# A change to a kernel

A Trainium2 kernel in raw Bass. Each change is traced through the code before it is run; then its result is given, and at the end why.

## The inputs

From the reference program:

~~~python
kernel_name = 'mk_early_fusion_d2_tok_img256_r4_3bea68'
~~~

The reference program's inputs, by name, type and shape:

~~~text
x: float32 [8, 3, 128, 128]
txt: float32 [8, 128, 64]
L0_tok_Wp: float32 [768, 64]
L0_tok_bp: float32 [64]
L0_tok_W1: float32 [2, 64]
L0_tok_b1: float32 [64]
L0_tok_W2: float32 [64, 64]
L0_tok_b2: float32 [64]
L0_attn_W_alpha: float32 [64, 64]
L0_attn_W_beta: float32 [64, 64]
L0_attn_W_unary: float32 [64, 64]
L0_attn_b_unary: float32 [64]
L0_attn_W_r: float32 [64, 64]
L0_ffn_ln1_w: float32 [64]
L0_ffn_ln2_w: float32 [64]
L0_ffn_wq: float32 [64, 64]
L0_ffn_wk: float32 [32, 64]
L0_ffn_wv: float32 [32, 64]
L0_ffn_wo: float32 [64, 64]
L0_ffn_router_w: float32 [8, 64]
L0_ffn_w1: float32 [8, 170, 64]
L0_ffn_w2: float32 [8, 64, 170]
L0_ffn_w3: float32 [8, 170, 64]
L1_attn_Wt: float32 [64, 32]
L1_attn_Wx: float32 [32, 64]
L1_attn_bh: float32 [32]
L1_attn_Wa: float32 [32, 1]
L1_attn_ba: float32 [1]
L1_ffn_Wr: float32 [64, 8]
L1_ffn_br: float32 [8]
L1_ffn_W1: float32 [8, 64, 128]
L1_ffn_b1: float32 [8, 128]
L1_ffn_W2: float32 [8, 128, 64]
L1_ffn_b2: float32 [8, 64]
L1_ffn_gamma: float32 [64]
L1_ffn_beta: float32 [64]
~~~

## The kernel

This version passes the check below. Parts that the changes do not touch are left out, as marked.

~~~python
from contextlib import ExitStack
import numpy as np
import concourse.bass as bass
from concourse import mybir
ALU = mybir.AluOpType
ACT = mybir.ActivationFunctionType
F32 = mybir.dt.float32
BF16 = mybir.dt.bfloat16
X = mybir.AxisListType.X
B = 8
CH, HW, PS = 3, 128, 16
NPS = HW // PS
NPATCH = NPS * NPS
TXT = 128
N = NPATCH + TXT
D = 64
P = N // 2
NT = 2 * B
TOK = B * N
KC = CH * PS * PS // 128
PAIRS = B // 2
CW = 2 * N
NH, NKV, HD = 4, 2, 16
NE, HID = 8, 170
HALL = NE * HID
MT = -(-HALL // 128)
MPAD = MT * 128
U = 32
IB = 128 // U
NCH = P // IB
RND = 8
FE = 128
CAP = float(-(-TOK * 5 // (4 * 8)))
NEG = -1e30
# ... lines 35 to 41 stand in the diff
ROOT = {}
_at = 0
for _name, _n in (("z1", PAIRS), ("xn", PAIRS), ("z2", 1), ("xr", PAIRS), ("z3", PAIRS), ("z4", PAIRS), ("y", PAIRS)):
    ROOT[_name] = _at
    _at += _n
W64 = {}
# ... lines 48 to 54 stand in the diff
NW64 = _at
# ... lines 56 to 74 stand in the diff
            "gmm",
            "z1", "zT_mm", "zT", "gv_mm", "v_sb", "zv_mm", "zv", "p_mm", "p_sb", "lo_mm", "hz1", "h1",
            "xn", "z2", "xT_mm", "xT", "v_mm", "vall", "qk_mm", "rope_cs", "keys", "s_mm", "nmax", "mT_mm", "mT",
            "st_mm", "p_exp", "p_sel", "sq", "mx0", "y_mm", "y_rec", "y_sb", "pr_mm", "x2",
            "xr", "rT_mm", "rT", "lg_mm", "lg_max", "lg_exp", "wp3", "wT_mm", "wT", "up0_mm", "u3", "up1_mm", "up_mm", "silu", "bw", "hh",
            "dn_mm", "ym", "ymT_mm", "h2",
# ... lines 81 to 87 stand in the diff
        eyes = sb("eyes", [128, NEYE])
        xP = sb("xP", [128, KC, B * NPATCH])
        wpT = sb("wpT", [128, KC, D])
        t66 = sb("t66", [D + 2, D])
        t3 = sb("t3", [3, D + NPATCH])
        hid = sb("hid", [D + 2, NPATCH])
        idb = sb("idb", [128, 128], BF16)
        sel = sb("sel", [128, MPAD], BF16)
        GT = sb("GT", [D, D])
        GC = sb("GC", [128, 2 * D])
        def w(name, lo=0, hi=None):
            at, n = W64[name]
            return w64[:, at + lo:at + (n if hi is None else hi)]
        def c(name):
            at, n = C128[name]
            return c128[:, at:at + n]
        ident = eyes[:, 0:128]
        H = sb("H", [P, NT, D])
        Z = sb("Z", [P, NT, D])
        Y = sb("Y", [P, NT, D])
# ... lines 108 to 116 left out
        dg = sb("dg", [P, NT])
        TA = sb("TA", [128, TOK])
# ... lines 119 to 122 left out
        Vall = sb("Vall", [P, NT, NKV, 2 * HD])
        mT = sb("mT", [128, B, N])
        mx = sb("mx", [P, B, 2, 128])
        SP_ = sb("SP_", [128, 2, 2, NH, 3 * P])
        mask = sb("mask", [P, P], BF16)
# ... lines 128 to 130 left out
        ones = sb("ones", [128, 128])
# ... lines 132 to 142 left out
        qp = sb("qp", [P, 2, B, 3, U], BF16)
        qr = sb("qr", [P, NT, U])
        kb = xP[0:3 * U, 0:3, :].rearrange("p k n -> p (k n)")
        khi = xP[0:3 * U, 3:5, :].rearrange("p k n -> p (k n)").bitcast(BF16)[:, 0:TOK]
        RH = sb("RH", [3 * U + 6, B, 2, N], BF16)
        LQ_ = sb("LQ_", [128, B, NCH, 128], BF16)
        LQ = LQ_[0:3 * U + 6]
        TH = SP_[:, :, :, :, :].rearrange("p a b c d -> p (a b c d)")[:, 0:12 * CW].rearrange("p (s j n) -> p s j n", s=4, j=3)
        AL = mT[:, 0:2, :]
        ast = sb("ast", [128, 2, 4])
        PT2 = mT[0:P, 2:4, :]
# ... lines 154 to 170 stand in the diff
            for x in dims:
                n *= x
            v = ps[0:rows, i, 0:n]
            if len(dims) == 2:
                v = v.rearrange("p (a b) -> p a b", a=dims[0])
            if len(dims) == 3:
                v = v.rearrange("p (a b c) -> p a b c", a=dims[0], b=dims[1])
            return v
        chosen = bank(7, P, 4, NT * NE).rearrange("p k (t e) -> p k t e", t=NT)
        pr, oh = chosen[:, 0], chosen[:, 1:4]
        total = bank(2, P, NT)
        def mm(out_, lhsT, rhs, start=True, stop=True, **k):
            return nc.tensor.matmul(out_, lhsT, rhs, start=start, stop=stop, **k)
        def bc(ap, n):
            return ap.unsqueeze(2).to_broadcast([ap.shape[0], ap.shape[1], n])
        def after(eng, name, n):
            if not isinstance(n, int) or n > 0:
                eng.wait_ge(S[name], n)
        block = ctx.enter_context(nc.Block())
        @block.sync
        def _(sp):
            for k in range(0, KC, 2):
                sp.dma_start(xP[:, k, :], patches[:, k, :]).then_inc(S["ld_x0"], 16)
            sp.dma_start(eyes[:, :], eye_d).then_inc(S["ld_eye"], 16)
            sp.dma_start(H[NPATCH:P, 0:NT:2, :], txt[:, 0:P - NPATCH, :].rearrange("b p d -> p b d")
                         ).then_inc(S["ld_txt"], 16)
            sp.dma_start(H[:, 1:NT:2, :], txt[:, P - NPATCH:TXT, :].rearrange("b p d -> p b d")
                         ).then_inc(S["ld_txt"], 16)
            sp.dma_start(c128[:, :], c128_d).then_inc(S["ld_c"], 16)
# ... lines 200 to 205 stand in the diff
                for half in range(2):
                    sp.dma_start(qrows[half, images].rearrange("b a p u -> p (b a) u"),
                                 qp[:, half, images, :, :].rearrange("p b a u -> p (b a) u")).then_inc(S["st_q"], 16)
                sp.wait_ge(S["st_q"], 32 * (c0 + 1))
                for b in range(2 * c0, 2 * c0 + 2):
                    for half in range(2):
                        row = 3 * U + 3 * half
                        sp.dma_start(LQ[row:row + 3, b, :, :].rearrange("o c q -> o (c q)"),
                                     qrows[half, b].rearrange("a p u -> a (p u)")).then_inc(S[f"ld_q{c0}"], 16)
            for g in range(PAIRS):
                if g < PAIRS - 1:
                    sp.wait_ge(S["y_out"], g + 1)
                else:
                    sp.wait_ge(S["y_last"], 1)
                for i in range(2):
                    sp.dma_start(out[2 * g:2 * g + 2, i * P:(i + 1) * P, :].rearrange("b p d -> p b d"),
                                 Y[:, 4 * g + i:4 * g + 4:2, :]).then_inc(S["st_out"], 16)
            sp.wait_ge(S["st_out"], 32 * PAIRS)
        @block.gpsimd
        def _(pool):
            pool.dma_start(idb[:, :], idb_d).then_inc(S["ld_b"], 16)
            pool.dma_start(sel[:, :], sel_d).then_inc(S["ld_b"], 16)
            pool.dma_start(mask[:, :], mask_d).then_inc(S["ld_b"], 16)
            pool.dma_start(RH[3 * U:3 * U + 6, :, :, :], hot_d).then_inc(S["ld_hot"], 16)
# ... lines 230 to 245 left out
            nc.gpsimd.tensor_tensor(HZ[:, :, :], H[:, :, :], Z[:, :, :], ALU.add).then_inc(S["hz1"], 1)
# ... lines 247 to 273 left out
            def with_beta(t, n):
                nc.gpsimd.tensor_tensor(H[:, t, :], H[:, t, :], c("beta")[0:P].unsqueeze(1).to_broadcast([P, n, D]),
                                        ALU.add).then_inc(S["hb"], 1)
            pool.wait_ge(S["z5"], PAIRS - 1)
            with_beta(slice(0, NT - 4), NT - 4)
            inv_root("z4", PAIRS - 1, rstd)
            pool.wait_ge(S["z5"], PAIRS)
            with_beta(slice(NT - 4, NT), 4)
            pool.wait_ge(S["hb"], 2)
            def last_sum(g):
# ... lines 284 to 286 left out
                nc.gpsimd.tensor_tensor(Y[:, t, :], Y[:, t, :], bc(rstd[:, t], D), ALU.mult).then_inc(S["y_unit"], 1)
                pool.wait_ge(S["y_unit"], g + 1)
                nc.gpsimd.tensor_tensor(Y[:, t, :], Y[:, t, :], H[:, t, :], ALU.add).then_inc(S["y_out"], 1)
# ... lines 290 to 294 left out
        def _(act):
            act.dma_start(wpT[:, :, :], wpatch).then_inc(S["ld_tok"], 16)
            act.dma_start(t66[:, :], tok66).then_inc(S["ld_tok"], 16)
            act.dma_start(t3[:, :], tok3).then_inc(S["ld_tok"], 16)
            for k in range(1, KC, 2):
                act.dma_start(xP[:, k, :], patches[:, k, :]).then_inc(S["ld_x1"], 16)
            act.dma_start(w64[:, :], w64_d).then_inc(S["ld_w64"], 16)
# ... lines 302 to 304 left out
            nc.scalar.copy(embS[:, :], bank(4, 128, B * NPATCH)).then_inc(S["emb"], 1)
# ... lines 306 to 309 left out
            nc.scalar.copy(GT[:, :], bank(3, D, D)).then_inc(S["gc_ready"], 1)
            def feature_major(dst, done, ready):
                for g in range(PAIRS):
                    act.wait_ge(done, g + 1)
                    nc.scalar.copy(dst[0:D, g * CW:(g + 1) * CW], bank(g, D, CW)).then_inc(ready, 1)
            def rows_in(q):
                act.wait_ge(S["zT_mm"], q + 1)
                nc.scalar.copy(TA[0:D, q * CW:(q + 1) * CW], bank(q, D, CW)).then_inc(S["zT"], 1)
            def values_in(q):
                act.wait_ge(S["gv_mm"], q + 1)
                nc.scalar.copy(V[:, 4 * q:4 * q + 4, :], bank(4 + q, P, 4, 2 * D)[:, :, D:2 * D]).then_inc(S["v_sb"], 1)
            def sums_in(half):
                act.wait_ge(S["zv_mm"], half + 1)
                nc.scalar.copy(ZV[:, 4 * D * half:4 * D * (half + 1)], bank(half, D, 4 * D)).then_inc(S["zv"], 1)
            def products_in(half):
                act.wait_ge(S["p_mm"], half + 1)
                nc.scalar.copy(PB[0:D, 4 * half:4 * half + 4, :], bank(2 + half, D, 4, D)).then_inc(S["p_sb"], 1)
# ... lines 327 to 338 left out
            for g in range(PAIRS):
                act.wait_ge(S["xT_mm"], g + 1)
                nc.scalar.copy(TB[0:D, g * CW:(g + 1) * CW], bank(XB[g], D, CW)).then_inc(S["xT"], 1)
            act.wait_ge(S["v_mm"], 1)
            nc.scalar.copy(Vall[:, :, :, 0:HD].rearrange("p t k e -> p (t k) e"), bank(4, P, NT * NKV, HD)).then_inc(S["vall"], 1)
            for g in range(PAIRS):
                act.wait_ge(S["mT_mm"], g + 1)
                nc.scalar.copy(mT[:, 2 * g:2 * g + 2, :].rearrange("p b n -> p (b n)"), bank(4 + g, 128, CW)).then_inc(S["mT"], 1)
# ... lines 347 to 359 left out
            for g in range(PAIRS):
                act.wait_ge(S["rT_mm"], g + 1)
                nc.scalar.copy(TA[:, g * CW:(g + 1) * CW], bank(g, 128, CW)).then_inc(S["rT"], 1)
            act.wait_ge(S["lg_max"], 1)
            nc.scalar.activation(pr, lg[:, :, :], ACT.Exp).then_inc(S["lg_exp"], 1)
            def silu_of(g, m):
                rows = min(128, HALL - 128 * m)
# ... lines 367 to 369 left out
            for m in range(MT):
                if m == EARLY:
                    act.wait_ge(S["wT_mm"], 1)
                    nc.scalar.copy(wT[:, :].rearrange("p (a b) -> p a b", a=2),
                                   ps[:, 5:7, :].bitcast(BF16)[:, :, 0:TOK // 2]).then_inc(S["wT"], 1)
                act.wait_ge(S["up0_mm"], m + 1)
                silu_of(0, m)
                if m < POOLED:
                    act.wait_ge(S["silu"], m + 1)
                    nc.scalar.copy(bw[:, m % 2, :], ps[:, 3 * (m % 2) + 1, 0:CW]).then_inc(S["u3"], 1)
            def silus(g):
                for m in range(MT):
                    act.wait_ge(S["up1_mm"], (g - 1) * MT + (m + 1))
# ... lines 383 to 389 left out
            def out_ready(g):
                act.wait_ge(S["dn_mm"], g * MT + MT)
                nc.scalar.copy(ym[:, :], bank(6, 128, N)).then_inc(S["ym"], 1)
            def attention_rows(c0):
                act.wait_ge(S["aT_mm"], c0 + 1)
                nc.scalar.copy(TB[0:D, c0 * CW:(c0 + 1) * CW], bank(7, D, CW)).then_inc(S["aT"], 1)
            def biased_keys(c0):
                act.wait_ge(S["k_mm"], c0 + 1)
                nc.scalar.activation(kb[:, c0 * CW:(c0 + 1) * CW], bank(7, 3 * U, CW), ACT.Identity,
                                     bias=c("bh")[0:3 * U]).then_inc(S["kb"], 1)
# ... lines 400 to 402 left out
            def softmax_exp(b):
                act.wait_ge(S["amax"], b + 1)
                nc.scalar.activation(AL, AL, ACT.Exp).then_inc(S["aexp"], 1)
            def tanhs(b):
                for r in range(RND):
                    act.wait_ge(S["bld_mm"], b * RND + (r + 1))
# ... lines 409 to 414 left out
                        biased_keys(2 + b // 2)
                    if r == 3 and b > 0:
                        softmax_exp(b - 1)
            for b in range(B):
                tanhs(b)
            def last_features(g):
                act.wait_ge(S["fT_mm"], g + 1)
                nc.scalar.copy(TA[:, g * CW:(g + 1) * CW], bank(FT[g], 128, CW)).then_inc(S["fT"], 1)
            last_features(0)
# ... lines 424 to 455 stand in the diff
            def link(ins, base=0):
                count[0] += 1
                ins.then_inc(S["dve"], 1)
                dve.wait_ge(S["dve"], base + count[0])
            V_ = nc.vector
            def marked(ins):
                count[0] += 1
                ins.then_inc(S["dve"], 1)
                return count[0]
            def seen(n):
                dve.wait_ge(S["dve"], n)
# ... lines 467 to 474 left out
            def variance(g):
                t = slice(4 * g, 4 * g + 4)
                V_.tensor_scalar(rstd[:, t], mv[:, t, 1], 1e-5, None, ALU.add).then_inc(S["var"], 1)
# ... lines 478 to 482 left out
            def norm(src, dst, name, chunks=range(PAIRS)):
                ready = None
                for g in chunks:
                    n_stats = stats(src, g)
                    if ready is not None:
                        dve.wait_ge(S["rstd"], ROOT[name] + ready + 1)
                        standard(src, dst, rstd, ready).then_inc(S[name], 1)
# ... lines 490 to 494 left out
                standard(src, dst, rstd, ready).then_inc(S[name], 1)
# ... lines 496 to 498 left out
            dve.wait_ge(S["ld_txt"], 32)
# ... lines 500 to 506 left out
            for g in range(PAIRS + 1):
# ... lines 508 to 512 left out
                if g:
                    seen(n_centred[g - 1])
                    dve.wait_ge(S["rstd"], ROOT["z1"] + g)
                    scaled(Z, rstd, g - 1).then_inc(S["z1"], 1)
# ... lines 517 to 532 left out
            dve.wait_ge(S["ld_w64"], 16)
# ... lines 534 to 536 left out
            V_.tensor_scalar(w64[:, r0:w31], w64[:, r0:w31], w("ln2"), None, ALU.mult).then_inc(S["lnw_ready"], 1)
            def attended(q):
# ... lines 539 to 542 left out
                V_.scalar_tensor_tensor(H[:, t, :], Y[:, t, :], 1.0 / N, HZ[:, t, :], ALU.mult, ALU.add).then_inc(S["h1"], 1)
# ... lines 544 to 548 left out
            def second_stats(g):
# ... lines 550 to 552 left out
                V_.tensor_scalar(r2[:, t], mv[:, t, 1], 1.0 + 1e-6, 1e-11, ALU.mult, ALU.add).then_inc(S["var"], 1)
                if g == PAIRS - 1:
                    V_.tensor_scalar(rstd[:, :], mv[:, :, 1], 1e-5, None, ALU.add).then_inc(S["var"], 1)
# ... lines 556 to 584 left out
            for b in range(B):
# ... lines 586 to 588 left out
                V_.tensor_reduce(head_columns(b, 1), ps[0:P, bk:bk + NH, P:3 * P], axis=X, op=ALU.max).then_inc(S["nmax"], 1)
            dve.wait_ge(S["rstd"], ROOT["z2"] + 1)
            V_.tensor_tensor(Z[:, :, :], Z[:, :, :], bc(rstd[:, :], D), ALU.mult).then_inc(S["z2"], 1)
# ... lines 592 to 641 left out
            def unweighted(m):
                rows = min(128, HALL - 128 * m)
# ... lines 644 to 646 left out
            rank = c("rank")[0:P].unsqueeze(1).to_broadcast([P, NT, NE])
# ... lines 648 to 684 left out
            def weighted_0(m):
                rows = min(128, HALL - 128 * m)
# ... lines 687 to 730 left out
            def gated(g):
                for m in range(MT):
                    rows = min(128, HALL - 128 * m)
                    bk = 3 * (m % 2)
                    if m == 0:
                        dve.wait_ge(S["hh"], g * MT)
                    dve.wait_ge(S["silu"], g * MT + (m + 1))
                    V_.tensor_tensor(bw[0:rows, m % 2, :], silu[0:rows, m % 2, :], ps[0:rows, bk + 1, 0:CW],
                                     ALU.mult).then_inc(S["bw"], 1)
                    dve.wait_ge(S["bw"], g * MT + (m + 1))
                    dve.wait_ge(S["up_mm"], g * MT + (m + 1))
# ... lines 742 to 758 left out
                    if m == 10:
                        seen(n_mean)
                        dve.wait_ge(S["rstd"], ROOT["z3"] + g)
                        scaled(Z, rstd, g - 1).then_inc(S["z3"], 1)
            dve.wait_ge(S["bw"], MT)
# ... lines 764 to 771 left out
            def shift_rows(b):
                dve.wait_ge(S["al_mm"], (b + 1) * RND // 2)
                link(V_.tensor_reduce(ast[:, :, 0], bank(6, 128, 2, N), axis=X, op=ALU.max))
                link(V_.tensor_scalar(ast[:, :, 1], ast[:, :, 0], c("ba"), None, ALU.add))
                for k in range(2):
                    last = V_.tensor_scalar(AL[:, k, :], bank(6, 128, 2, N)[:, k, :], c("ba"), ast[:, k, 1:2],
                                            ALU.add, ALU.subtract)
                last.then_inc(S["amax"], 1)
            def divide_rows(b):
# ... lines 781 to 783 left out
                V_.tensor_tensor(AL, AL, bc(ast[:, :, 3], N), ALU.mult).then_inc(S["pn"], 1)
            def key_rows(b):
                dve.wait_ge(S["pt2_mm"], b + 1)
                rows = bank(7, P, 2, 256)
# ... lines 788 to 793 left out
            def add_context(b):
                dve.wait_ge(S["c_mm"], b + 1)
                V_.tensor_tensor(H[:, 2 * b:2 * b + 2, :], bank(7, P, 2, D), H[:, 2 * b:2 * b + 2, :],
                                 ALU.add).then_inc(S["h3"], 1)
            def feature_sums(g):
                dve.wait_ge(S["fT"], g + 1)
# ... lines 800 to 808 left out
            def ffn_input(g):
# ... lines 810 to 812 left out
                V_.tensor_tensor(XR[:, t, :, :], Y[:, t, :].unsqueeze(2).to_broadcast([P, 4, 2, D]),
                                 bc(rstd[:, t], D).unsqueeze(2).to_broadcast([P, 4, 2, D]), ALU.mult).then_inc(S["z4"], 1)
                V_.tensor_tensor(Z[:, t, :], Y[:, t, :], bc(rstd[:, t], D), ALU.mult).then_inc(S["z5"], 1)
# ... lines 816 to 841 left out
            V_.tensor_scalar(ms[0:D, :], ms[0:D, :], 1.0 / N, None, ALU.mult).then_inc(S["msum"], 1)
            dve.wait_ge(S["rl_mm"], 1)
            link(V_.tensor_reduce(rs[:, 0:1], bank(7, B, NE), axis=X, op=ALU.max))
            V_.tensor_scalar(rt[:, 0, :], bank(7, B, NE), rs[:, 0:1], None, ALU.subtract).then_inc(S["rl_max"], 1)
            dve.wait_ge(S["rl_exp"], 1)
            link(V_.reciprocal(rs[:, 1:2], rs[:, 1:2]))
            V_.tensor_scalar(rt[:, 2, :], rt[:, 1, :], rs[:, 1:2], None, ALU.mult).then_inc(S["wd"], 1)
            dve.wait_ge(S["ld_mm"], 1)
            link(V_.tensor_scalar(rt[:, 5, :], bank(6, B, NE), float(N), None, ALU.mult))
            link(V_.reciprocal(rt[:, 5, :], rt[:, 5, :]))
            link(V_.tensor_scalar(rt[:, 5, :], rt[:, 5, :], CAP, 1.0, ALU.mult, ALU.min))
            link(V_.tensor_tensor(rt[:, 2, :], rt[:, 2, :], rt[:, 5, :], ALU.mult))
            link(V_.tensor_reduce(rs[:, 2:3], rt[:, 2, :], axis=X, op=ALU.max))
            V_.tensor_scalar(rt[:, 3, :], rt[:, 2, :], rs[:, 2:3], None, ALU.subtract).then_inc(S["r2max"], 1)
# ... lines 856 to 907 stand in the diff
                variance(g)
                for t in range(4 * g, 4 * g + 4):
                    last = V_.scalar_tensor_tensor(Y[:, t, :], Y[:, t, :], mv[:, t, 0:1], c("gamma")[0:P],
                                                   ALU.subtract, ALU.mult)
                last.then_inc(S["y_mean"], 1)
            dve.wait_ge(S["hb"], 2)
            dve.wait_ge(S["y_mean"], PAIRS)
            dve.wait_ge(S["rstd"], ROOT["y"] + PAIRS)
            for t in range(NT - 4, NT):
                last = V_.scalar_tensor_tensor(Y[:, t, :], Y[:, t, :], rstd[:, t:t + 1], H[:, t, :], ALU.mult, ALU.add)
            last.then_inc(S["y_last"], 1)
        @block.tensor
        def _(pe):
            pe.wait_ge(S["ld_tok"], 48)
            mm(bank(0, D, NPATCH), t3[:, 0:D], t3[:, D:]).then_inc(S["hid_mm"], 1)
            pe.wait_ge(S["ld_x0"], 16 * (KC // 2))
            pe.wait_ge(S["ld_x1"], 16 * (KC // 2))
            pe.wait_ge(S["hid"], 1)
            pe.wait_ge(S["filled"], 1)
            for k in range(KC):
                low = D * (k % 2)
                mm(ps[low:low + D, 4, 0:B * NPATCH], wpT[:, k, :], xP[:, k, :], start=(k < 2), stop=(k == KC - 1),
                   skip_group_check=True)
            mm(ps[0:D, 4, 0:B * NPATCH].rearrange("p (b n) -> p b n", b=B), t66[:, :],
               hid[:, :].unsqueeze(1).to_broadcast([D + 2, B, NPATCH]), start=False, stop=True,
               skip_group_check=True).then_inc(S["emb_mm"], 1)
            pe.wait_ge(S["emb"], 1)
            pe.wait_ge(S["ld_eye"], 16)
# ... lines 936 to 938 left out
            pe.wait_ge(S["ld_w64"], 16)
            mm(bank(1, D, D), w("Wa")[0:D], w("Wb")[0:D])
            mm(bank(2, D + 1, D), w("Wu")[0:D], w("WrT")[0:D])
            mm(bank(3, D, D), w("Wb")[0:D], w("Wa")[0:D]).then_inc(S["gmm"], 1)
            pe.wait_ge(S["ld_c"], 16)
# ... lines 944 to 949 left out
            def keep_busy(n, bk=7):
                for _ in range(n):
                    mm(bank(bk, 128, 512), idb[:, :], idb[:, :].unsqueeze(1).to_broadcast([128, 4, 128]))
# ... lines 953 to 966 left out
            def through_weights(half):
                pe.wait_ge(S["zv"], half + 1)
                mm(bank(2 + half, D, 4 * D), GT[:, :], ZV[:, 4 * D * half:4 * D * (half + 1)]).then_inc(S["p_mm"], 1)
# ... lines 970 to 975 left out
            pe.wait_ge(S["ld_b"], 48)
# ... lines 977 to 1023 left out
            def scores(b):
# ... lines 1025 to 1027 left out
                for t in range(2):
                    for h in range(NH):
                        rows, a = slice(32 * h, 32 * h + 32), (2 * b + t) * P
# ... lines 1031 to 1054 left out
            def key_scores(b):
# ... lines 1056 to 1060 left out
                for part in range(2):
                    for k in range(2):
                        for h in range(NH):
                            rows = slice(32 * h, 32 * h + 32)
                            dst = ps[0:P, h, 2 * k * P:(2 * k + 2 - k) * P]
# ... lines 1066 to 1071 left out
            def weigh(b):
                pe.wait_ge(S["p_sel"], b + 1)
                after(pe, "x2", b - 3)
                for v in range(2):
                    for k in range(2):
                        for h in range(NH):
                            weights = Vall[:, 2 * b + k, h // 2, :] if v == 0 else ones[0:P, 0:32]
                            last = mm(ps[32 * h:32 * h + 32, 4 + b % 4, v * N + k * P:(v + 1) * N], weights,
                                      PT[:, b % 2, h, 2 * k * P:(2 * k + 2 - k) * P], start=(v == 0 and k == 0), stop=(k == 1),
                                      skip_group_check=True)
# ... lines 1082 to 1122 left out
            def up(g, m):
                rows = min(128, HALL - 128 * m)
# ... lines 1125 to 1133 left out
            def spread_weights(g, m):
                rows = min(128, HALL - 128 * m)
# ... lines 1136 to 1138 left out
            def down(g, m):
                rows = min(128, HALL - 128 * m)
# ... lines 1141 to 1143 left out
                w2 = c("w2").rearrange("p (m d) -> p m d", m=MT)[0:rows, m, :]
# ... lines 1145 to 1153 left out
            for m in range(MT):
                if m == 1:
                    pe.wait_ge(S["lg_max"], 1)
                if m == EARLY:
                    pe.wait_ge(S["wp3"], 1)
                    pe.wait_ge(S["ld_b"], 48)
                    for t in range(NT):
                        dst = ps[:, 5 + t // 8, :].bitcast(BF16)[:, (t % 8) * P:(t % 8 + 1) * P]
# ... lines 1162 to 1173 left out
            def attention_input(c0):
                pe.wait_ge(S["z3"], c0 + 1)
# ... lines 1176 to 1178 left out
            def attention_keys(c0):
                pe.wait_ge(S["aT"], c0 + 1)
                mm(bank(7, 3 * U, CW), w("wx"), TB[:, c0 * CW:(c0 + 1) * CW]).then_inc(S["k_mm"], 1)
            def attention_products(c0):
                pe.wait_ge(S["kb"], c0 + 1)
# ... lines 1184 to 1215 left out
            pe.wait_ge(S["ld_hot"], 16)
            pe.wait_ge(S["ld_rep"], 16 * B)
            was = c("was").rearrange("p (r u) -> p r u", r=RND)
# ... lines 1219 to 1225 left out
            def contract(b, r):
                pe.wait_ge(S["tanh"], b * RND + (r + 2))
# ... lines 1228 to 1286 left out
                            pe.wait_ge(S["aT"], PAIRS)
                        if b == 3:
                            pe.wait_ge(S["kb"], PAIRS)
                        keys_first(b - 1)
            for b in range(B):
                image(b)
            def last_transposes(g):
                pe.wait_ge(S["z4"], g + 1)
                for t in range(4):
# ... lines 1296 to 1380 stand in the diff
            L1_attn_Wx, L1_attn_bh, L1_attn_Wa, L1_attn_ba, L1_ffn_Wr, L1_ffn_br, L1_ffn_W1, L1_ffn_b1,
            L1_ffn_W2, L1_ffn_b2, L1_ffn_gamma, L1_ffn_beta):
    f = np.float32
    a = np.asarray
    def zeros(*s):
        return np.zeros(s, f)
    xp = a(x).reshape(B, CH, NPS, PS, NPS, PS).transpose(1, 3, 5, 0, 2, 4).reshape(KC, 128, B * NPATCH)
    d = {"patches": xp.transpose(1, 0, 2), "wpatch": a(L0_tok_Wp).reshape(KC, 128, D).transpose(1, 0, 2),
         "txt": a(txt)}
    wq, wk = a(L0_ffn_wq), a(L0_ffn_wk)
    def heads(wt, per, halves):
        o = zeros(D, 128)
        for h in range(NH):
            rows = wt[(h // per) * HD:(h // per + 1) * HD]
            for n, swap in enumerate(halves):
                at = 32 * h + n * HD
                o[:, at:at + HD] = (np.concatenate([rows[HD // 2:], rows[:HD // 2]]) if swap else rows).T
        return o
    def rows128(top, below=None):
        o = zeros(128, top.shape[1])
        o[:D] = top
        if below is not None:
            o[D:D + len(below)] = below
# ... lines 1404 to 1418 stand in the diff
    xy = np.stack([gx.ravel(), gy.ravel(), np.full(NPATCH, NPS - 1)]).astype(f) / f(NPS - 1)
    d["tok3"] = np.concatenate([np.concatenate([a(L0_tok_W1), a(L0_tok_b1)[None]]), xy], 1)
    inv = 1.0 / 10000.0 ** (np.arange(0, HD, 2, dtype=f) / HD)
    ang = np.outer(np.concatenate([inv, inv]).astype(f), np.arange(N, dtype=f)).astype(f)
    half = 2 * NH
    cos = np.tile(np.cos(ang), (half, 1))
    sin = np.tile(np.sin(ang) * np.where(np.arange(HD) < HD // 2, -1, 1)[:, None], (half, 1))
    first = (np.arange(128) % 32 < HD)[:, None]
    i = np.arange(P)
    d["mask"] = np.where(i[None] > i[:, None], NEG, 0).astype(f)
    wo = zeros(128, D)
    for h in range(NH):
        wo[32 * h:32 * h + HD] = a(L0_ffn_wo).T[HD * h:HD * (h + 1)]
    w2 = zeros(MPAD, D)
    w2[:HALL] = a(L0_ffn_w2).transpose(0, 2, 1).reshape(HALL, D)
    was = zeros(IB, U, RND, IB * RND)
    for r in range(RND):
        for q in range(IB):
            was[q, :, r, IB * r + q] = a(L1_attn_Wa)[:, 0]
    d["eye"] = np.concatenate([np.eye(128, dtype=f), np.tile(np.eye(D, dtype=f), (2, 1))], 1)
    cc = {"qtab": np.where(first, cos, sin), "cos": cos, "sin": sin,
          "neg": np.broadcast_to(np.where(np.arange(128) % 32 == 0, -1, 0)[:, None], (128, P)),
# ... lines 1441 to 1448 stand in the diff
    owner[:HALL] = np.arange(HALL) // HID
    sel = zeros(128, MPAD)
    for at in (0, 64):
        sel[at:at + 3 * NE] = np.concatenate([owner[None] == np.arange(NE)[:, None]] * 3)
    d["sel"] = sel
    halves = (np.tile(np.eye(U), (3, IB * NCH)) * 0x3F80).astype(np.uint16)
    d["rep"] = halves.view(f)
    hot = np.zeros((2, 3, B, 2, N), f)
    hot[0, :, :, 0], hot[1, :, :, 1] = 1, 1
    d["hot"] = hot.reshape(6, B, 2, N)
    return {k: np.ascontiguousarray(v) for k, v in d.items()}
def kernel(**inputs):
# ... lines 1461 to 1465 left out
    for name in _ARGS:
        arrays[f"in_{name}_dram"] = d[name]
        args.append(nc.dram_tensor(f"in_{name}_dram", d[name].shape, mybir.dt.from_np(d[name].dtype),
                                   kind="ExternalInput").ap())
    args.append(nc.dram_tensor("out_dram", (B, N, D), F32, kind="ExternalOutput").ap())
# ... lines 1471 to 1473 left out
~~~

## The check

Each version is built for the chip and then run in the instruction-level simulator with its race detector on. The run must end, and the outputs must be finite and agree with the reference within bounds. A version can fail by a data race, a semaphore race, a deadlock, NaN or inf, wrong values, a read of memory that it has not written, or a refusal by the build. The simulator fills memory that was never written with NaN and refuses most reads of bytes that still belong to an earlier tile.

## Change 1, to the kernel above

~~~diff
--- before.py
+++ after.py
@@ -35,7 +35,6 @@
 EARLY = 7
 POOLED = 6
 FT = (3, 4, 5, 6)
-EAGER = 8
 QK = (5, 0)
 XB = (0, 1, 3, 3)
 FILLS = 13
@@ -48,7 +47,7 @@
 _at = 0
 for _name, _n in (("Wa", D), ("Wb", D), ("Wu", D + 1), ("WrT", D), ("ln1", 1),
                   ("q", 128), ("k", 128), ("ks", 128), ("v", NKV * HD),
-                  ("rw", NE), ("w13", HALL), ("e1", NE // 2 * FE), ("ln2", 1),
+                  ("rw", NE), ("w13", HALL), ("ln2", 1),
                   ("wt", U), ("wx", 3 * U), ("wr", NE)):
     W64[_name] = (_at, _n)
     _at += _n
@@ -56,19 +55,20 @@
 C128 = {}
 _at = 0
 for _name, _n in (("qtab", N), ("cos", N), ("sin", N), ("neg", P), ("rank", NE), ("wo", D),
-                  ("w2", MT * D), ("was", RND * U), ("ba", 1), ("bh", 1), ("b1", NE), ("gamma", D), ("beta", D),
-                  ("e2", NE * D), ("b2", NE)):
+                  ("w2", MT * D), ("was", RND * U), ("ba", 1), ("bh", 1), ("gamma", D), ("beta", D)):
     C128[_name] = (_at, _n)
     _at += _n
 NC128 = _at
 NEYE = 128 + D
-def early_fusion(nc, patches, wpatch, txt, w64_d, tok66, tok3, eye_d, c128_d, idb_d, sel_d, rep_d, mask_d, hot_d, out):
+ET = FE + D + 2
+NEX = NE * ET + D + NE
+def early_fusion(nc, patches, wpatch, txt, w64_d, tok66, tok3, eye_d, c128_d, idb_d, sel_d, rep_d, mask_d, hot_d, experts_d, out):
     qrows = nc.dram_tensor("qrows", (2, B, 3, P, U), BF16, kind="Internal").ap()
     with ExitStack() as ctx:
         def sb(name, shape, dt=F32):
             return ctx.enter_context(nc.sbuf_tensor(name, shape, dt))
         S = {n: ctx.enter_context(nc.semaphore(n)) for n in (
-            "ld_x0", "ld_x1", "ld_txt", "ld_eye", "ld_w64", "ld_c", "ld_tok", "ld_b", "ld_hot", "ld_rep", "st_q", "ld_q0", "ld_q1", "ld_q2", "ld_q3", "st_out",
+            "ld_x0", "ld_x1", "ld_txt", "ld_eye", "ld_w64", "ld_c", "ld_tok", "ld_b", "ld_hot", "ld_ex", "ld_rep", "st_q", "ld_q0", "ld_q1", "ld_q2", "ld_q3", "st_out",
             "filled", "gc_ready", "gt_ready", "lnw_ready",
             "dve", "var", "rstd", "fo",
             "hid_mm", "hid", "emb_mm", "emb", "embT", "h0",
@@ -81,7 +81,7 @@
             "z3", "aT_mm", "aT", "q_mm", "q_read", "k_mm", "qp", "kb", "kp", "bld_mm", "tanh", "al_mm", "amax", "aexp", "pn",
             "pt2_mm", "pt2", "c_mm", "h3",
             "z4", "fT_mm", "fT", "msum", "rl_mm", "rl_max", "rl_exp", "ld_mm", "r2max", "r2exp", "p_less", "e2exp",
-            "wd", "idx", "z5", "hb", "dg", "wB_mm", "wbc", "w2s", "b2", "e1_mm", "gelu", "e2_mm", "oT",
+            "wd", "z5", "hb", "dg", "idx", "wk_mm", "wbc", "wdT_mm", "wdT", "take_mm", "w1s", "w2s", "e1_mm", "gelu",
             "o_mm", "y_mean", "y_unit", "y_out", "y_last")}
         w64 = sb("w64", [128, NW64])
         c128 = sb("c128", [128, NC128])
@@ -154,17 +154,19 @@
         ms = sb("ms", [128, B])
         rt = sb("rt", [B, 16, NE])
         rs = sb("rs", [B, 24])
-        dgw = Vall[0:B].rearrange("p t k e -> p (t k e)")[:, 0:B * NE]
-        wb2 = sb("wb2", [128, B, NE])
-        b2rows = sb("b2rows", [128, PAIRS])
-        wBC = sb("wBC", [128, B, NE])
+        EX = sb("EX", [128, NEX])
         m8 = sb("m8", [B, 8])
         i8 = sb("i8", [B, 8], mybir.dt.uint32)
-        W2S = SP_[:, :, :, :, :].rearrange("p a b c d -> p (a b c d)")[:, 0:B * NE * D].rearrange(
-            "p (b e d) -> p b e d", b=B, e=NE)
-        G1 = LQ_[:, :, :, :].rearrange("p b c q -> p (b c q)").bitcast(F32).rearrange(
-            "p (g e n) -> p g e n", g=PAIRS, e=NE)
-        oT = mT[:, 4:6, :]
+        chosen8 = sb("chosen8", [B, 2, NE])
+        dgw = sb("dgw", [B, B, 2])
+        wdT = sb("wdT", [NE, B])
+        wBC = sb("wBC", [128, B, 2])
+        b1s = sb("b1s", [128, PAIRS, 2, 2])
+        flat_sp = SP_[:, :, :, :, :].rearrange("p a b c d -> p (a b c d)")
+        W1S = flat_sp[:, 0:B * FE].rearrange("p (b f) -> p b f", b=B)
+        W2S = flat_sp[:, B * FE:B * FE + 2 * B * D].rearrange("p (g k i d) -> p g k i d", g=PAIRS, k=2, i=2)
+        G1 = LQ_[:, :, :, :].rearrange("p b c q -> p (b c q)").bitcast(F32)[:, 0:2 * TOK].rearrange(
+            "p (g k i n) -> p g k i n", g=PAIRS, k=2, i=2)
         ps = ctx.enter_context(nc.psum_tensor("ps", [128, 8, 512], F32))
         def bank(i, rows, *dims):
             n = 1
@@ -200,6 +202,7 @@
             chunks = LQ[0:3 * U, :, :, :].rearrange("p b c q -> p b (c q)").bitcast(F32)
             for b in range(B):
                 sp.dma_start(chunks[:, b, :], rep_d).then_inc(S["ld_rep"], 16)
+            sp.dma_start(EX[:, :], experts_d).then_inc(S["ld_ex"], 16)
             for c0 in range(PAIRS):
                 images = slice(2 * c0, 2 * c0 + 2)
                 sp.wait_ge(S["qp"], c0 + 1)
@@ -424,32 +427,34 @@
             softmax_exp(B - 1)
             last_features(1)
             last_features(2)
-            def gelus(numbers):
-                for n in numbers:
-                    c0, e = n // NE, n % NE
-                    act.wait_ge(S["e1_mm"], n + 1)
-                    nc.scalar.activation(G1[:, 2 * c0:2 * c0 + 2, e, :], ps[:, 2 * (n % 3):2 * (n % 3) + 2, 0:CW], ACT.Gelu,
-                                         bias=c("b1")[:, e:e + 1]).then_inc(S["gelu"], 1)
-            gelus(range(EAGER))
             last_features(PAIRS - 1)
             act.wait_ge(S["rl_max"], 1)
             nc.scalar.activation(rt[:, 1, :], rt[:, 0, :], ACT.Exp, accum_out=rs[:, 1:2]).then_inc(S["rl_exp"], 1)
             act.wait_ge(S["r2max"], 1)
             nc.scalar.activation(rt[:, 4, :], rt[:, 3, :], ACT.Exp, accum_out=rs[:, 3:4]).then_inc(S["r2exp"], 1)
             act.wait_ge(S["p_less"], 1)
-            nc.scalar.activation(rt[:, 13, :], rt[:, 13, :], ACT.Exp).then_inc(S["e2exp"], 1)
-            def token_rows(g):
-                if g == 0:
-                    act.wait_ge(S["b2"], 1)
-                act.wait_ge(S["e2_mm"], g + 1)
-                after(act, "o_mm", g - 1)
-                nc.scalar.activation(oT[:, g % 2, :], bank(6 + g % 2, 128, N), ACT.Identity, bias=b2rows[:, g:g + 1]
-                                     ).then_inc(S["oT"], 1)
-            gelus(range(EAGER, 2 * NE - 2))
-            token_rows(0)
-            gelus(range(2 * NE - 2, 2 * NE))
-            for g in range(1, PAIRS):
-                token_rows(g)
+            nc.scalar.activation(rt[:, 14, 0:2], rt[:, 13, 0:2], ACT.Exp, accum_out=rs[:, 12:13]).then_inc(S["e2exp"], 1)
+            nc.scalar.activation(rt[:, 15, 0:2], rt[:, 13, 0:2], ACT.Gelu)
+            def taken_rows(g):
+                act.wait_ge(S["take_mm"], g + 1)
+                for k in range(2):
+                    rows = slice(D * k, D * k + D)
+                    nc.scalar.copy(W1S[rows, 2 * g:2 * g + 2, :],
+                                   ps[rows, 4 + k, 0:2 * ET].rearrange("p (i x) -> p i x", i=2)[:, :, 0:FE]
+                                   ).then_inc(S["w1s"], 1)
+            def gelus(g):
+                for i in range(2):
+                    act.wait_ge(S["e1_mm"], 4 * g + 2 * i + 2)
+                    if i == 0:
+                        act.wait_ge(S["w2s"], g + 1)
+                    for k in range(2):
+                        nc.scalar.activation(G1[:, g, k, i, :], ps[:, 2 * (g % 2) + k, i * N:(i + 1) * N], ACT.Gelu,
+                                             bias=b1s[:, g, k, i:i + 1]).then_inc(S["gelu"], 1)
+            taken_rows(0)
+            for g in range(PAIRS):
+                if g < PAIRS - 1:
+                    taken_rows(g + 1)
+                gelus(g)
         @block.vector
         def _(dve):
             count = [0]
@@ -856,52 +861,43 @@
             dve.wait_ge(S["r2exp"], 1)
             link(V_.reciprocal(rs[:, 3:4], rs[:, 3:4]))
             link(V_.tensor_scalar(rt[:, 7, :], rt[:, 4, :], rs[:, 3:4], None, ALU.mult))
-            def first_max8(src, dst, s):
-                link(V_.tensor_reduce(s, src, axis=X, op=ALU.max))
-                link(V_.tensor_scalar(dst, src, s, None, ALU.is_equal))
-                link(V_.tensor_tensor(dst, dst, c("rank")[0:B], ALU.mult))
-                link(V_.tensor_reduce(rs[:, 4:5], dst, axis=X, op=ALU.max))
-                link(V_.tensor_scalar(dst, dst, rs[:, 4:5], None, ALU.is_equal))
             link(V_.max(m8[:, :], rt[:, 7, :]))
+            V_.tensor_scalar(rt[:, 13, 0:2], m8[:, 0:2], m8[:, 0:1], None, ALU.subtract).then_inc(S["p_less"], 1)
             V_.max_index(i8[:, :], m8[:, :], rt[:, 7, :]).then_inc(S["idx"], 1)
-            link(V_.tensor_reduce(rs[:, 7:8], rt[:, 7, :], axis=X, op=ALU.max))
-            V_.tensor_scalar(rt[:, 13, :], rt[:, 7, :], rs[:, 7:8], None, ALU.subtract).then_inc(S["p_less"], 1)
-            first_max8(rt[:, 7, :], rt[:, 8, :], rs[:, 5:6])
-            link(V_.scalar_tensor_tensor(rt[:, 9, :], rt[:, 8, :], -2.0, rt[:, 7, :], ALU.mult, ALU.add))
-            first_max8(rt[:, 9, :], rt[:, 10, :], rs[:, 6:7])
-            link(V_.tensor_tensor(rt[:, 11, :], rt[:, 8, :], rt[:, 10, :], ALU.add))
+            dve.wait_ge(S["idx"], 1)
+            V_.tensor_tensor(chosen8[:, :, :], i8[:, 0:2].unsqueeze(2).to_broadcast([B, 2, NE]),
+                             EX[0:B, NE * ET + D:NEX].unsqueeze(1).to_broadcast([B, 2, NE]), ALU.is_equal)
             dve.wait_ge(S["e2exp"], 1)
-            link(V_.tensor_tensor(rt[:, 11, :], rt[:, 11, :], rt[:, 13, :], ALU.mult))
-            link(V_.tensor_reduce(rs[:, 12:13], rt[:, 11, :], axis=X, op=ALU.add))
-            link(V_.reciprocal(rs[:, 12:13], rs[:, 12:13]))
-            link(V_.tensor_scalar(rt[:, 12, :], rt[:, 11, :], rs[:, 12:13], None, ALU.mult))
-            eye = ident[0:B, 0:B]
-            V_.tensor_tensor(dgw.rearrange("p (b e) -> p b e", b=B), rt[:, 12, :].unsqueeze(1).to_broadcast([B, B, NE]),
-                             bc(eye, NE), ALU.mult).then_inc(S["dg"], 1)
-            dve.wait_ge(S["wB_mm"], 1)
-            V_.tensor_copy(wBC[:, :, :], bank(7, 128, B, NE)).then_inc(S["wbc"], 1)
+            link(V_.reciprocal(rs[:, 13:14], rs[:, 12:13]))
+            link(V_.tensor_scalar(rt[:, 12, 0:2], rt[:, 14, 0:2], rs[:, 13:14], None, ALU.mult))
+            V_.tensor_tensor(dgw[:, :, :], rt[:, 12, 0:2].unsqueeze(1).to_broadcast([B, B, 2]),
+                             bc(ident[0:B, 0:B], 2), ALU.mult).then_inc(S["dg"], 1)
+            link(V_.tensor_tensor(chosen8[:, :, :], chosen8[:, :, :], bc(rt[:, 12, 0:2], NE), ALU.mult))
+            V_.tensor_tensor(rt[:, 11, :], chosen8[:, 0, :], chosen8[:, 1, :], ALU.add).then_inc(S["dg"], 1)
+            dve.wait_ge(S["wk_mm"], 1)
+            V_.tensor_copy(wBC[:, :, :], bank(7, 128, B, 2)).then_inc(S["wbc"], 1)
+            dve.wait_ge(S["wdT_mm"], 1)
+            V_.tensor_copy(wdT[:, :], ps[0:NE, 6, 0:B]).then_inc(S["wdT"], 1)
             dve.wait_ge(S["wbc"], 1)
-            def scale_weights(b):
-                V_.tensor_tensor(W2S[:, b, :, :], c("e2").rearrange("p (e d) -> p e d", e=NE),
-                                 bc(wBC[:, b, :], D), ALU.mult).then_inc(S["w2s"], 1)
-            scale_weights(0)
-            n_products = marked(V_.tensor_tensor(wb2[:, :, :], wBC[:, :, :], c("b2").unsqueeze(1).to_broadcast([128, B, NE]),
-                                                 ALU.mult))
-            scale_weights(1)
-            seen(n_products)
-            V_.tensor_reduce(b2rows[0:D, :], wb2[0:D, 0:B:2, :], axis=X, op=ALU.add)
-            V_.tensor_reduce(b2rows[D:128, :], wb2[D:128, 1:B:2, :], axis=X, op=ALU.add).then_inc(S["b2"], 1)
-            for b in range(2, B):
-                scale_weights(b)
+            def scale_experts(g):
+                dve.wait_ge(S["take_mm"], g + 1)
+                dve.wait_ge(S["w1s"], 2 * g + 2)
+                taken = ps[:, 4:6, 0:2 * ET].rearrange("p k (i x) -> p k i x", i=2)
+                V_.tensor_copy(b1s[:, g, :, :], taken[:, :, :, FE + D])
+                V_.tensor_tensor(W2S[:, g, :, :, :], taken[:, :, :, FE:FE + D],
+                                 wBC[:, 2 * g:2 * g + 2, :].rearrange("p i k -> p k i").unsqueeze(3).to_broadcast([128, 2, 2, D]),
+                                 ALU.mult).then_inc(S["w2s"], 1)
+            for g in range(2):
+                scale_experts(g)
             dve.wait_ge(S["z5"], PAIRS)
             def with_residual(g):
                 dve.wait_ge(S["o_mm"], g + 1)
-                V_.tensor_tensor(Y[:, 4 * g:4 * g + 4, :].rearrange("p (i h) d -> p i h d", i=2),
-                                 Z[:, 4 * g:4 * g + 4, :].rearrange("p (i h) d -> p i h d", i=2),
-                                 ps[0:P, 6 + g % 2, N:N + 4 * D].rearrange("p (h i d) -> p i h d", h=2, i=2), ALU.add
+                V_.tensor_tensor(Y[:, 4 * g:4 * g + 4, :], Z[:, 4 * g:4 * g + 4, :], bank(6 + g % 2, P, 4, D), ALU.add
                                  ).then_inc(S["fo"], 1)
             for g in range(PAIRS):
                 with_residual(g)
+                if g < 2:
+                    scale_experts(g + 2)
                 dve.wait_ge(S["fo"], g + 1)
                 seen(stats(Y, g))
                 seen(moments(g))
@@ -1296,85 +1292,79 @@
                     last = nc.tensor.transpose(bank(FT[g], 128, 4, P)[:, t, :],
                                                XR[:, 4 * g + t, :, :].rearrange("p a d -> p (a d)"), ident[0:P, 0:P])
                 last.then_inc(S["fT_mm"], 1)
-            def hidden(n, i):
-                e, g = n % NE, n // NE * 2 + i
-                if i == 0:
-                    after(pe, "gelu", n - 2)
-                pe.wait_ge(S["fT"], g + 1)
-                k = e % 2
-                made = mm(ps[:, 2 * (n % 3) + i, 0:CW], w("e1", e // 2 * FE, (e // 2 + 1) * FE)[64 * k:64 * k + 64],
-                          TA[64 * k:64 * k + 64, g * CW:(g + 1) * CW])
-                if i == 1:
-                    made.then_inc(S["e1_mm"], 1)
-            def step(n):
-                hidden(n - 1, 1)
-                if n < 2 * NE:
-                    hidden(n, 0)
-            def mix(g, experts):
-                if experts[0] == 0:
-                    after(pe, "fo", g - 1)
-                    pe.wait_ge(S["w2s"], 2 * g + 2)
-                pe.wait_ge(S["gelu"], g // 2 * NE + experts[-1] + 1)
-                for e in experts:
-                    for i in range(2):
-                        last = mm(ps[64 * i:64 * i + 64, 6 + g % 2, 0:N], W2S[:, 2 * g + i, e, :],
-                                  G1[:, g, e, i * N:(i + 1) * N],
-                                  start=(e == 0), stop=(e == NE - 1), skip_group_check=True)
-                if experts[-1] == NE - 1:
-                    last.then_inc(S["e2_mm"], 1)
-            def mixed_to_tokens(g):
-                pe.wait_ge(S["oT"], g + 1)
-                for t in range(2):
-                    last = nc.tensor.transpose(ps[0:P, 6 + g % 2, N + 2 * D * t:N + 2 * D * (t + 1)],
-                                               oT[:, g % 2, t * P:(t + 1) * P], ident)
+            def take(g):
+                if g == 0:
+                    pe.wait_ge(S["ld_ex"], 16)
+                    pe.wait_ge(S["fT"], PAIRS)
+                after(pe, "w2s", g)
+                for i in range(2):
+                    for k in range(2):
+                        last = mm(ps[:, 4 + k, i * ET:i * ET + ET - 1], ident, EX[:, bass.ds(picks[2 * g + i][k] * ET, ET - 1)])
+                last.then_inc(S["take_mm"], 1)
+            def hidden(g):
+                pe.wait_ge(S["w1s"], 2 * g + 2)
+                after(pe, "gelu", 4 * (g - 1))
+                for i in range(2):
+                    for k in range(2):
+                        rows = slice(D * k, D * k + D)
+                        mm(ps[:, 2 * (g % 2) + k, i * N:(i + 1) * N], W1S[rows, 2 * g + i, :],
+                           TA[rows, (2 * g + i) * N:(2 * g + i + 1) * N]).then_inc(S["e1_mm"], 1)
+            def mix(g):
+                pe.wait_ge(S["wdT"], 1)
+                pe.wait_ge(S["w2s"], g + 1)
+                after(pe, "fo", g - 1)
+                dst = bank(6 + g % 2, P, 2, 2, D)
+                for i in range(2):
+                    mm(dst[:, i], wdT[:, 2 * g + i:2 * g + i + 1].to_broadcast([NE, P]),
+                       EX[0:NE, NE * ET:NE * ET + D].unsqueeze(1).to_broadcast([NE, 2, D]),
+                       start=True, stop=False, skip_group_check=True)
+                for i in range(2):
+                    pe.wait_ge(S["gelu"], 4 * g + 2 * i + 2)
+                    for t in range(2):
+                        for k in range(2):
+                            last = mm(dst[:, i, t], G1[:, g, k, i, t * P:(t + 1) * P], W2S[:, g, k, i, :],
+                                      start=False, stop=(k == 1), skip_group_check=True)
                 last.then_inc(S["o_mm"], 1)
             contract(B - 1, RND - 2)
             last_transposes(0)
             last_transposes(1)
             values(B - 2)
             last_transposes(2)
-            hidden(0, 0)
-            step(1)
             keys_first(B - 1)
-            step(2)
             values(B - 1)
-            pe.wait_ge(S["fT"], PAIRS - 1)
-            for n in range(3, EAGER + 1):
-                step(n)
+            keep_busy(12, 0)
             last_transposes(PAIRS - 1)
+            keep_busy(4, 0)
             pe.wait_ge(S["msum"], 1)
             mm(bank(7, B, NE), ms[:, :], w("wr")).then_inc(S["rl_mm"], 1)
-            step(EAGER + 1)
+            keep_busy(6, 0)
             pe.wait_ge(S["wd"], 1)
             mm(bank(6, B, NE), ones[0:B, 0:B], rt[:, 2, :]).then_inc(S["ld_mm"], 1)
-            step(EAGER + 2)
-            keep_busy(16, 7)
-            step(EAGER + 3)
+            keep_busy(9, 0)
             pe.wait_ge(S["idx"], 1)
-            vals = []
+            picks = []
             for b in range(B):
-                _, v = nc.values_load_multi_w_load_instructions(i8[b:b + 1, 0:2], engines=[mybir.EngineType.PE], min_val=0, max_val=NE - 1,
-                           skip_runtime_bounds_check_because="the index is of one of NE columns")
-                vals.append(v)
-            mm(ps[0:128, 6, 400:464], ident, c128[:, bass.ds(vals[3][1] * 64, 64)])
+                _, pick = nc.values_load_multi_w_load_instructions(
+                    i8[b:b + 1, 0:2], engines=[mybir.EngineType.PE], min_val=0, max_val=NE - 1,
+                    skip_runtime_bounds_check_because="a column's number of the NE compared")
+                picks.append(pick)
+            take(0)
             pe.wait_ge(S["dg"], 1)
-            mm(bank(7, 128, B * NE), ones[0:B, :], dgw).then_inc(S["wB_mm"], 1)
-            step(EAGER + 4)
-            step(EAGER + 5)
-            mix(0, range(NE))
-            step(EAGER + 6)
-            step(EAGER + 7)
-            step(EAGER + 8)
-            mix(1, range(NE))
-            mixed_to_tokens(0)
-            mix(2, range(NE - 2))
-            mixed_to_tokens(1)
-            mix(2, range(NE - 2, NE))
-            mix(3, range(NE // 2))
-            mixed_to_tokens(2)
-            mix(3, range(NE // 2, NE))
-            mixed_to_tokens(3)
-_ARGS = ("patches", "wpatch", "txt", "w64", "tok66", "tok3", "eye", "c128", "idb", "sel", "rep", "mask", "hot")
+            mm(bank(7, 128, 2 * B), ones[0:B, :], dgw[:, :, :].rearrange("p b k -> p (b k)")).then_inc(S["wk_mm"], 1)
+            pe.wait_ge(S["dg"], 2)
+            mm(ps[0:NE, 6, 0:B], rt[:, 11, :], ident[0:B, 0:B]).then_inc(S["wdT_mm"], 1)
+            hidden(0)
+            take(1)
+            hidden(1)
+            mix(0)
+            take(2)
+            hidden(2)
+            mix(1)
+            take(3)
+            hidden(3)
+            mix(2)
+            mix(3)
+_ARGS = ("patches", "wpatch", "txt", "w64", "tok66", "tok3", "eye", "c128", "idb", "sel", "rep", "mask", "hot", "experts")
 def _layout(x, txt, L0_tok_Wp, L0_tok_bp, L0_tok_W1, L0_tok_b1, L0_tok_W2, L0_tok_b2, L0_attn_W_alpha,
             L0_attn_W_beta, L0_attn_W_unary, L0_attn_b_unary, L0_attn_W_r, L0_ffn_ln1_w, L0_ffn_ln2_w, L0_ffn_wq,
             L0_ffn_wk, L0_ffn_wv, L0_ffn_wo, L0_ffn_router_w, L0_ffn_w1, L0_ffn_w2, L0_ffn_w3, L1_attn_Wt,
@@ -1404,15 +1394,23 @@
         return o
     w1, w3 = (a(x).reshape(HALL, D).T for x in (L0_ffn_w1, L0_ffn_w3))
     ln1, ln2 = (a(x)[:, None] for x in (L0_ffn_ln1_w, L0_ffn_ln2_w))
-    e1 = a(L1_ffn_W1).transpose(1, 0, 2)
+    experts = zeros(128, NEX)
+    each = experts[:, 0:NE * ET].reshape(128, NE, ET)
+    each[:, :, 0:FE] = np.concatenate([a(L1_ffn_W1).transpose(1, 0, 2)] * 2)
+    each[:, :, FE:FE + D] = a(L1_ffn_W2).transpose(1, 0, 2)
+    each[:, :, FE + D] = a(L1_ffn_b1).T
+    experts[:, 0:NE * ET] = each.reshape(128, NE * ET)
+    experts[0:NE, NE * ET:NE * ET + D] = a(L1_ffn_b2)
+    experts[:, NE * ET + D:] = np.arange(NE, dtype=f)
+    d["experts"] = experts
     cols = {"Wa": a(L0_attn_W_alpha), "Wb": a(L0_attn_W_beta),
             "Wu": np.concatenate([a(L0_attn_W_unary), a(L0_attn_b_unary)[:, None]], 1), "WrT": a(L0_attn_W_r).T,
             "ln1": ln1, "ln2": ln2,
             "q": heads(wq, 1, (0, 1)), "k": heads(wk, NH // NKV, (0, 0)), "ks": heads(wk, NH // NKV, (1, 1)), "v": a(L0_ffn_wv).T, "rw": a(L0_ffn_router_w).T,
             "w13": w1,
             "wt": a(L1_attn_Wt), "wx": np.concatenate([a(L1_attn_Wx).T] * 3, 1),
-            "e1": e1[:, 0::2].reshape(D, NE // 2 * FE), "wr": a(L1_ffn_Wr)}
-    below = {"w13": w3, "e1": e1[:, 1::2].reshape(D, NE // 2 * FE), "ln2": ln2, "wr": a(L1_ffn_br).reshape(1, NE)}
+            "wr": a(L1_ffn_Wr)}
+    below = {"w13": w3, "ln2": ln2, "wr": a(L1_ffn_br).reshape(1, NE)}
     d["w64"] = np.concatenate([rows128(cols[n], below.get(n)) for n in W64], 1)
     d["tok66"] = np.concatenate([a(L0_tok_W2), a(L0_tok_b2)[None], a(L0_tok_bp)[None]])
     gx, gy = np.meshgrid(np.arange(NPS), np.arange(NPS), indexing="ij")
@@ -1441,8 +1439,7 @@
           "rank": np.broadcast_to(np.arange(NE, 0, -1).astype(f), (128, NE)), "wo": wo,
           "w2": w2.reshape(MT, 128, D).transpose(1, 0, 2).reshape(128, MT * D), "was": was.reshape(128, RND * U),
           "ba": np.broadcast_to(a(L1_attn_ba), (128, 1)), "bh": np.concatenate([a(L1_attn_bh)] * 4)[:, None],
-          "b1": a(L1_ffn_b1).T, "gamma": np.broadcast_to(a(L1_ffn_gamma), (128, D)), "beta": np.broadcast_to(a(L1_ffn_beta), (128, D)),
-          "e2": a(L1_ffn_W2).transpose(1, 0, 2).reshape(FE, NE * D), "b2": np.tile(a(L1_ffn_b2).T, (2, 1))}
+          "gamma": np.broadcast_to(a(L1_ffn_gamma), (128, D)), "beta": np.broadcast_to(a(L1_ffn_beta), (128, D))}
     d["c128"] = np.concatenate([cc[n] for n in C128], 1).astype(f)
     d["idb"] = np.eye(128).astype(f)
     owner = np.full(MPAD, -1)
~~~

### Trace

1. The hunks in order.
   - Constants: EAGER goes. "e1" leaves W64; "b1", "e2", "b2" leave C128. ET = 128+64+2 = 194 and NEX = 8·194+64+8 = 1624 arrive, with `experts_d` and semaphore "ld_ex".
   - Semaphores: "wk_mm", "wdT_mm", "wdT", "take_mm", "w1s" replace "wB_mm", "b2", "e2_mm", "oT".
   - Buffers: `EX`, `chosen8`, `dgw`, `wdT`, `wBC`, `b1s`. `W1S` and `W2S` lie over `SP_`, `G1` over `LQ_`.
   - SP: one load of `EX`, incrementing ld_ex by 16.
   - ACT: `taken_rows` reads banks 4 and 5; `gelus` reads banks 0 to 3.
   - DVE: top two from `m8`/`i8`, one-hot `chosen8`, weights, `scale_experts`, residual from banks 6 and 7.
   - PE: `take`, `hidden`, `mix`, and keep_busy on bank 0.
   - Host: `experts` is filled.

2. Shapes: N = 192, CW = 384, P = 96. `take` writes columns 0:193 and 194:387 of banks 4 and 5, inside 512. Its readers use 0:128, 128:192 and column 192 of each block, never the unwritten column 193. The second start clears bits but leaves the finished first block's data. `hidden` writes 0:192 and 192:384. `mix` needs 2·2·64 = 256 columns. All fit.

3. Space: `EX` takes 6496 bytes per partition. The tables lose 512 + 528 columns, 4160 bytes, and `wb2` and the larger `wBC` go as well. Growth is near 2 KiB, and a total cannot be formed because many allocations are left out.

4. Who orders the load of `EX`? The writer is `sp.dma_start(EX[:, :], experts_d).then_inc(S["ld_ex"], 16)`. The name ld_ex is new, so every wait on it must be in the diff. There is exactly one, `pe.wait_ge(S["ld_ex"], 16)` inside `take(0)`.
   PE's reads of `EX` in `take` and `mix` follow that wait. DVE also reads it: `EX[0:B, NE * ET + D:NEX]`, operand of the `is_equal` that makes `chosen8`. Before it stands only `dve.wait_ge(S["idx"], 1)`, and idx is incremented by DVE's own `max_index`.

5. Could an earlier wait carry ld_ex to DVE? PE reaches `take(0)` only after `pe.wait_ge(S["idx"], 1)` and the index loads, so everything DVE received from PE by then predates PE's ld_ex wait. ACT never waits ld_ex. SP does not wait on it, and goes on to `S["qp"]` and `S["st_q"]`. Later SP transfers are waited for through ld_q0 to ld_q3, but the Trainium skill's DMA page says completion is not FIFO per issuing engine and only the full completion count shows that the data landed. So the DMA write of `EX` and the DVE read are ordered by nothing. The load is issued long before, so the numbers may well be right in time, but the ordering is absent on every schedule.

6. DVE chain after that: `chosen8` is written without an increment, then two `link` calls on later DVE instructions finish before it is read, and the engine is FIFO. The product is linked before the add into `rt[:, 11, :]`. `dgw` has dg 1 and `rt[:, 11, :]` has dg 2, each waited by PE. `m8` is linked before its readers. These close.

7. Banks 4 and 5: `take(0)` waits fT at 4, so the feature copies have left them. For g=1 `after(pe, "w2s", 1)` follows DVE's reads, and DVE itself waited `w1s` at 2, so ACT's copies are done. g=3 needs w2s 3. ACT and DVE do not read these banks together, because `scale_experts` waits w1s at 2g+2. This closes.

8. Banks 0 to 3: for g=0, `hidden` issues i=0 into banks 0 and 1 (e1_mm 1, 2), then i=1 into the same banks at columns 192:384 (e1_mm 3, 4). `gelus(0)` at i=0 waits `e1_mm` at 2 and w2s at 1, then reads banks 0 and 1, columns 0:192. Does anything hold the third and fourth matmuls off? w2s 1 depends on take_mm 1 and w1s 2, not on them. At g=2 the pair is again e1_mm 10 against matmuls 11 and 12. PE may therefore write bank 0 while ACT reads it, in the same quadrants. The Trainium skill's PSUM page makes that a collision even at disjoint columns. w2s usually comes later than the short matmuls for g=0, so on a chip an overlap of the two depends on timing.

9. Banks 6 and 7: bank 6 holds the density product, read by linked DVE operations, then wdT, whose copy is waited by `pe.wait_ge(S["wdT"], 1)` in `mix(0)`. Bank 7's wBC copy precedes w2s. mix(2) needs fo 1 and mix(3) needs fo 2. The bias matmul starts each i with stop=False, and i=1's start clears bits in the shared bank before any expert product. i=0's bias columns then have clear bits.

10. Does that lose the bias of i=0? Both bias matmuls are issued first: i=0 writes columns 0:128 with first_mm, then i=1's first_mm clears the bits of the whole 2 KiB bank over the same three quadrants. The next matmul on `dst[:, 0, 0]`, k=0 with start=False, finds clear bits and overwrites the bias. k=1 then adds. So b2 is lost for even images if start maps to first_mm. This is a wrong value wherever L1_ffn_b2 is nonzero; its values are not shown.

11. Deadlock: PE runs take0, hidden0, take1, hidden1, mix0, take2, hidden2, mix1, take3, hidden3, mix2, mix3. ACT runs taken0, taken1, gelus0, taken2, gelus1, and so on. take(2) wants w2s 2, which DVE gives before any residual. gelus(1) waits behind taken2, whose take comes before mix1. take(3) wants w2s 3, given after residual 0, whose mix0 is done. DVE's scale 3 needs take 4 and o_mm 2, both ahead. No cycle.

12. Legality: the row halves of `W1S` and `TA` start at 0 or 64 together, and k selects different banks. The sixteen register-held picks on PE are a build risk, and nothing printed decides it.

13. Weighing: the unordered read of `EX` by DVE is present on every schedule and stands earlier in the program than the `mix` bit clearing. The ACT/PE bank overlap is also a race. The lost bias would show only in the final comparison. The forecast is that the race detector stops the run, most likely at the `EX` read.

Verdict before the run: it fails with a data race (chance of passing: 6 in 100).

### Result

The version failed with a data race.

~~~text
PsumBankConflict: PSUM bank conflict (core 0): Activation READ(ps) and the earlier PE WRITE(ps) both use PSUM bank 2, partitions 0-31, and nothing orders them: the earlier instruction is PE instruction #1651 and engine Activation is only synchronized with PE instructions through #1650.
Prior Instruction I-4107 :  PE Matmult out=[dt.float32@ps_set+1216:[[4096, 128], [1, 192]]] in=[dt.float32@TA_set+1344:[[1536, 64], [1, 192]], dt.float32@SP__set+896:[[4608, 64], [1, 128]]] start_tensor_calc=True stop_tensor_calc=True tile_size=(64, 128) tile_position=(0, 0)  update:S[e1_mm]++1
Current Instruction I-791 : ACT Activation wait:S[w2s]>=4 out=[dt.float32@LQ__set+2304:[[12288, 128], [1, 192]]] in=[dt.float32@ps_set+1024:[[4096, 128], [1, 192]], dt.float32@b1s_set+12:[[16, 128], [1, 1]], 1, 0] func=ActivationFunctionType.Gelu  update:S[gelu]++1
~~~

## Trying a fix

The Gelu waiting for w2s 4 is g=3. It reads bank 2 from offset 1024, i=0, k=0. The PE write at 1216 is i=1, k=0. `4 * g + 2 * i + 2` waits for e1_mm 14, the two i=0 products, through #1650; #1651 is the third. For g below 3, `taken_rows(g + 1)` waits for a take issued after `hidden(g)`; g=3 has none. The `gelus` wait brought by the change must cover all four products, 4g+4, before either bank is read.

Two further ordering slips are mended. By steps 4 and 5, nothing orders DVE's `EX` read after its load, so DVE needs ld_ex 16. By step 10, `mix`'s second start clears the first bias's bits, so only i=0 may start; i=1 then overwrites cleared columns.

~~~diff
--- before.py
+++ after.py
@@ -445,5 +445,5 @@
             def gelus(g):
                 for i in range(2):
-                    act.wait_ge(S["e1_mm"], 4 * g + 2 * i + 2)
+                    act.wait_ge(S["e1_mm"], 4 * g + 4)
                     if i == 0:
                         act.wait_ge(S["w2s"], g + 1)
@@ -866,4 +866,5 @@
             V_.max_index(i8[:, :], m8[:, :], rt[:, 7, :]).then_inc(S["idx"], 1)
             dve.wait_ge(S["idx"], 1)
+            dve.wait_ge(S["ld_ex"], 16)
             V_.tensor_tensor(chosen8[:, :, :], i8[:, 0:2].unsqueeze(2).to_broadcast([B, 2, NE]),
                              EX[0:B, NE * ET + D:NEX].unsqueeze(1).to_broadcast([B, 2, NE]), ALU.is_equal)
@@ -1318,5 +1319,5 @@
                     mm(dst[:, i], wdT[:, 2 * g + i:2 * g + i + 1].to_broadcast([NE, P]),
                        EX[0:NE, NE * ET:NE * ET + D].unsqueeze(1).to_broadcast([NE, 2, D]),
-                       start=True, stop=False, skip_group_check=True)
+                       start=(i == 0), stop=False, skip_group_check=True)
                 for i in range(2):
                     pe.wait_ge(S["gelu"], 4 * g + 2 * i + 2)
~~~

At g=3 the wait becomes e1_mm 16, so all four products precede the first Gelu. `hidden(g)` needs only earlier gelus, so no cycle arises; SP issues the `EX` load before its qp waits, so ld_ex adds none either. The i=1 bias finds bits cleared by i=0 over the same quadrants. The build and most of the run are already behind the old failure. What remains is a late fault in mix(3) or the output, or wrong values that the race hid. Chance of passing: 87 in 100.

The patched version passed the check.

The pass confirms the g=3 cure; the patched version was not run on a chip. It gives up the last i=0 Gelus beside the i=1 products; giving i its own banks would keep that overlap, but one g would then take all of banks 0 to 3. "before either bank is read" is stricter than the rule: the Gelu on bank 2 needs only `e1_mm` 15, since the fourth product goes to bank 3. The `EX` wait and bias start were not tested alone. "nothing orders" ignored left-out lines, and the failing run had passed that read unflagged. "Two further ordering slips": the bias is a bit fault. "needs only earlier gelus": `hidden` waits for `w1s` too.

## Why change 1 failed

The deciding rule is in the Trainium skill's PSUM page: two engines on one bank and quadrant at the same time collide even at disjoint columns. Before the change, `e1_mm` rose only on the i=1 product and each Gelu waited for n+1, so both products of its two banks were counted. A chip would be harmed whenever the two overlap in time (not run).

The trace in hindsight. The leading cause was wrong: steps 5 and 13 chose the `EX` read. Step 8 had the real mechanism, on the wrong trips.

Step 8, "PE may therefore write bank 0 while ACT reads it": false for g=0 and g=2, since `taken_rows` waits for `take_mm` 2 and 4 first. Only g=3 is open, in banks 2 and 3.

Step 5, "ordered by nothing": false if the `EX` load (128 partitions) and the `st_q` stores (96) each use 16 engines and left-out lines link them on to DVE. Each engine's strongly ordered increment then puts `EX` before the `st_q` count for which SP waits. In that case the added `ld_ex` wait on DVE is only spare order.

Step 13, "most likely at the `EX` read": the run stopped at a PSUM bank instead.

Step 10's lost bias follows from the bit clearing over a whole bank. The patched version removes it by starting only at i=0, but no run showed that fault.

To carry over. When two engines share a PSUM bank by column halves, count the reader's wait against every matmul into that bank that does not itself wait for the reader, and check the last trip separately, because a wait meant for the next trip's prefetch may be all that protects the others.
